# A change to a kernel

A Trainium2 kernel in Tile for eight cores. Each change is traced through the code before it is run; then its result is given, and at the end why.

## The inputs

From the reference program:

~~~python
kernel_name = 'mk_metaformer_d1_conv_nchw512_r4_dc0041'
~~~

The reference program's inputs, by name, type and shape, before any split over the cores:

~~~text
x: bfloat16 [16, 128, 28, 28]
L0_conv_dw_w: bfloat16 [128, 1, 3, 3]
L0_conv_dw_b: bfloat16 [128]
L0_conv_bn1_g: bfloat16 [128]
L0_conv_bn1_b: bfloat16 [128]
L0_conv_bn1_m: bfloat16 [128]
L0_conv_bn1_v: bfloat16 [128]
L0_conv_pw_w: bfloat16 [128, 128, 1, 1]
L0_conv_pw_b: bfloat16 [128]
L0_conv_bn2_g: bfloat16 [128]
L0_conv_bn2_b: bfloat16 [128]
L0_conv_bn2_m: bfloat16 [128]
L0_conv_bn2_v: bfloat16 [128]
L0_ffn_Wr: bfloat16 [128, 8]
L0_ffn_W1: bfloat16 [8, 128, 512]
L0_ffn_b1: bfloat16 [8, 512]
L0_ffn_W2: bfloat16 [8, 512, 128]
L0_ffn_b2: bfloat16 [8, 128]
~~~

## The kernel

This version passes the check below.

~~~python
import numpy as np
import ml_dtypes
from concourse import bass, mybir
from concourse.libnrt import get_dma_mask_from_physical, logical_to_physical_core_id, CoreAddress
F32 = mybir.dt.float32
BF = mybir.dt.bfloat16
U32 = mybir.dt.uint32
ACT = mybir.ActivationFunctionType
OP = mybir.AluOpType
AX = mybir.AxisListType
NCH = 16
CT = 98
KS = 24
NE = 8
D = 128
TOK = NCH * CT
CAP = 1024
ITERS = 3
KP = 32
PAY = 26
GROUPS = [list(range(8))]
def input_shard_spec():
    return {"x": (("core_a", "core_b", "hbm"), None, None, None)}
def _const_table():
    p = np.arange(128)
    cols = {}
    cols["ident"] = np.eye(128)
    cols["mean"] = np.full((128, 128), 1.0 / 128)
    cols["g8"] = (p[:, None] % 8 == p[None, :] % 8)
    cols["s16"] = (p[:, None] // 8 == np.arange(16)[None, :])
    cols["me"] = (p[:, None] % 8 == np.arange(8)[None, :])
    cols["mc4"] = ((p[:, None] // 8) % 4 == np.arange(4)[None, :])
    sel = np.zeros((128, 4, 8))
    for q in p:
        sel[q, (q // 8) // 4, q % 8] = 1
    cols["selge"] = sel.reshape(128, 32)
    cols["cent"] = np.eye(128) - 1.0 / 128
    cols["mc16"] = (p[:, None] // 8 == np.arange(16)[None, :])
    cols["io98"] = np.tile(np.arange(98.0)[None, :], (128, 1))
    off, at = {}, 0
    for k, v in cols.items():
        off[k] = (at, at + v.shape[1])
        at += v.shape[1]
    arr = np.concatenate([np.asarray(v, np.float32) for v in cols.values()], 1)
    return arr.astype(ml_dtypes.bfloat16), off
def _const32():
    p = np.arange(128)
    cols = {}
    cols["iop"] = p[:, None].astype(np.float32)
    st = np.zeros((128, ITERS, 3), np.float32)
    for k in range(ITERS):
        for i in range(3):
            st[:, k, i] = (i + 1) * 4.0 ** -(k + 1)
    cols["step"] = st.reshape(128, -1)
    cols["ident"] = np.eye(128)
    cols["g8"] = (p[:, None] % 8 == p[None, :] % 8)
    cols["g8m"] = (p[:, None] % 8 == p[None, :] % 8) / 128.0
    cols["mc16"] = (p[:, None] // 8 == np.arange(16)[None, :])
    cols["io16"] = np.tile(np.arange(16.0)[None, :], (128, 1))
    off, at = {}, 0
    for k, v in cols.items():
        off[k] = (at, at + v.shape[1])
        at += v.shape[1]
    return np.concatenate([np.asarray(v, np.float32) for v in cols.values()], 1), off
def kernel(tc, ins, outs):
    nc = tc.nc
    E = mybir.EngineType
    with tc.sbuf_pool(name="cst", bufs=1) as cst, tc.sbuf_pool(name="wk", bufs=1) as wk, \
            tc.sbuf_pool(name="rot", bufs=4) as rot, tc.psum_pool(name="ps", bufs=2) as ps:
        with tc.manual_schedule(engines={E.PE, E.DVE, E.Activation, E.Pool}):
            _body(tc, nc, ins, outs[0], cst, wk, rot, ps)
def _body(tc, nc, ins, out, cst, wk, rot, ps):
    PE, DV, AC, PO = nc.tensor, nc.vector, nc.scalar, nc.gpsimd
    x_d = ins["x"]
    cb_np, cbo = _const_table()
    cf_np, cfo = _const32()
    cb_d = nc.inline_tensor(cb_np, name="cb_table")
    cf_d = nc.inline_tensor(cf_np, name="cf_table")
    def bo():
        return ps.tile([128, 512], F32, name="o", bufs=3)
    def bh():
        return ps.tile([128, 512], F32, name="h", bufs=3)
    def by():
        return ps.tile([128, 512], F32, name="y", bufs=2)
    x_sb = wk.tile([128, 2, 784], BF, name="x_sb")
    cb = cst.tile([128, cb_np.shape[1]], BF, name="cb")
    cf = cst.tile([128, cf_np.shape[1]], F32, name="cf")
    dw = cst.tile([128, 9], BF, name="dw")
    prow = cst.tile([10, 128], BF, name="prow")
    pw = cst.tile([128, 128], BF, name="pw")
    wr = cst.tile([128, 8], BF, name="wr")
    b2r = cst.tile([128, 128], BF, name="b2r")
    w1 = cst.tile([128, NE, 512], BF, name="w1")
    w1l = cst.tile([128, NE, 512], BF, name="w1l")
    w1p = cst.tile([128, NE, 512], BF, name="w1p")
    w2 = cst.tile([128, NE, 4, 128], BF, name="w2")
    names = ["bn1_v", "bn2_v", "bn1_g", "bn2_g", "dw_b", "bn1_m", "bn1_b", "pw_b", "bn2_m", "bn2_b"]
    def row(eng, n):
        i = names.index(n)
        eng.dma_start(out=prow[i:i + 1, :], in_=ins["L0_conv_" + n][:].unsqueeze(0))
    nc.sync.dma_start(out=x_sb[:, 0, :], in_=x_d[0].rearrange("c h w -> c (h w)"))
    AC.dma_start(out=cb[:], in_=cb_d[:])
    PO.dma_start(out=dw[:], in_=ins["L0_conv_dw_w"][:].rearrange("c o h w -> c (o h w)"))
    nc.sync.dma_start(out=x_sb[:, 1, :], in_=x_d[1].rearrange("c h w -> c (h w)"))
    row(AC, "bn1_v")
    row(AC, "bn2_v")
    AC.preload_act_table_set("natural_log_exp_and_others")
    row(PO, "bn2_g")
    row(PO, "pw_b")
    row(PO, "bn2_m")
    for n in ["bn1_g", "dw_b", "bn1_m", "bn1_b", "bn2_b"]:
        row(nc.sync, n)
    PO.dma_start(out=pw[:], in_=ins["L0_conv_pw_w"][:].rearrange("o i h w -> o (i h w)"))
    PO.dma_start(out=wr[:], in_=ins["L0_ffn_Wr"][:])
    nc.sync.dma_start(out=cf[:], in_=cf_d[:])
    nc.sync.dma_start(out=w1[:], in_=ins["L0_ffn_W1"][:].rearrange("e d f -> d e f"))
    nc.sync.dma_start(out=w1l[0:127, :, :],
                      in_=ins["L0_ffn_W1"][:, 127, :].unsqueeze(0).to_broadcast([127, NE, 512]))
    nc.sync.dma_start(out=w1p[127:128, :, :], in_=ins["L0_ffn_b1"][:].unsqueeze(0))
    nc.sync.dma_start(out=w2[:], in_=ins["L0_ffn_W2"][:].rearrange("e (p t) d -> p e t d", t=4))
    PO.dma_start(out=b2r[:], in_=ins["L0_ffn_b2"][:].unsqueeze(0).to_broadcast([16, 8, 128]))
    def CB(k):
        return cb[:, cbo[k][0]:cbo[k][1]]
    def CF(k):
        return cf[:, cfo[k][0]:cfo[k][1]]
    wsrc = cst.tile([128, 512], BF, name="wsrc")
    DV.memset(wsrc[:], 0.0)
    eps = cst.tile([128, 4], F32, name="eps")
    DV.memset(eps[:, 0:1], 1e-6)
    DV.memset(eps[:, 1:2], 1e-5)
    DV.memset(eps[:, 2:3], float(np.float32(np.e)))
    wcf = cst.tile([128, 8], F32, name="wcf")
    wcb = cst.tile([128, 16], BF, name="wcb")
    xpad = wk.tile([128, 2, 30, 30], BF, name="xpad")
    DV.memset(xpad[:], 0.0)
    hT = [wk.tile([128, 4, 8, KP], BF, name="hT%d" % i) for i in range(3)]
    for t in hT:
        DV.memset(t[:], 0.0)
    xT = wk.tile([CT, NCH, D], BF, name="xT")
    PO.memset(xT[:, :, 127:128], 1.0)
    idxf = wk.tile([128, KP], BF, name="idxf")
    wVp = wk.tile([128, KP], BF, name="wVp")
    PO.memset(idxf[:], -1.0)
    PO.memset(wVp[:], 0.0)
    pay = wk.tile([128, PAY], F32, name="pay")
    PO.memset(pay[:, 24:26], 0.0)
    sel = cst.tile([128, NCH, CT], BF, name="sel")
    PO.tensor_copy(sel[:], CB("s16").unsqueeze(2).to_broadcast([128, NCH, CT]))
    b2c = cst.tile([128, NCH, D], BF, name="b2c")
    def w1sub(e):
        PO.tensor_tensor(w1p[0:127, e, :], w1[0:127, e, :], w1l[0:127, e, :], OP.subtract)
    prm = cst.tile([128, 10], F32, name="prm")
    P_ = {n: prm[:, i:i + 1] for i, n in enumerate(names)}
    sc = cst.tile([128, 8], F32, name="sc")
    bias1, bias2 = sc[:, 0:1], sc[:, 1:2]
    inv = sc[:, 6:8]
    inv1, inv2 = sc[:, 6:7], sc[:, 7:8]
    diag = cst.tile([128, 9, 128], BF, name="diag")
    pws = cst.tile([128, 128], BF, name="pws")
    pwt = cst.tile([128, 128], BF, name="pwt")
    h1 = wk.tile([128, 2, 784], BF, name="h1")
    am = wk.tile([128, 8], F32, name="am")
    pwm = wk.tile([128, 2, 128], BF, name="pwm")
    h2 = wk.tile([128, 2, 784], F32, name="h2")
    xcs, sqs, vps, rss, cps, pps = {}, {}, {}, {}, {}, {}
    def hs(i):
        return slice(392 * i, 392 * i + 392)
    warm = bh()
    for _ in range(7):
        PE.matmul(warm[:, 0:512], lhsT=wsrc[:, 0:128], rhs=wsrc[:], start=True, stop=True)
    def cen(i):
        xcs[i] = bo() if i < 3 else by()
        PE.matmul(xcs[i][:, 0:392], lhsT=CB("cent"), rhs=x_sb[:, i // 2, hs(i % 2)], start=True, stop=True)
    def sq(i):
        sqs[i] = rot.tile([128, 392], BF, name="sq")
        AC.activation(sqs[i][:], xcs[i][:, 0:392], ACT.Square)
    def var(i):
        vps[i] = bh()
        PE.matmul(vps[i][:, 0:392], lhsT=CB("mean"), rhs=sqs[i][:], start=True, stop=True)
    def ln(i):
        rss[i] = rot.tile([128, 392], F32, name="rs")
        AC.activation(rss[i][:], vps[i][:, 0:392], ACT.Ln, bias=eps[:, 0:1])
    def ex(i):
        AC.activation(rss[i][:], rss[i][:], ACT.Exp, scale=-0.5)
    def xhat(i):
        b, hh = divmod(i, 2)
        DV.scalar_tensor_tensor(xpad[:, b, 1 + 14 * hh:15 + 14 * hh, 1:29],
                                xcs[i][:, 0:392].rearrange("p (h w) -> p h w", w=28), inv1,
                                rss[i][:].rearrange("p (h w) -> p h w", w=28), OP.mult, OP.mult)
    def conv(i, t0=0, t1=9):
        b, hh = divmod(i, 2)
        if t0 == 0:
            cps[i] = bo()
        for t in range(t0, t1):
            dy, dx = divmod(t, 3)
            PE.matmul(cps[i][:, 0:392].rearrange("p (h w) -> p h w", w=28), lhsT=diag[:, t, :],
                      rhs=xpad[:, b, 14 * hh + dy:14 * hh + dy + 14, dx:dx + 28], start=t == 0, stop=t == 8)
    def h1e(i):
        b, hh = divmod(i, 2)
        AC.activation(h1[:, b, hs(hh)], cps[i][:, 0:392], ACT.Relu, bias=bias1)
    def max1(i):
        b, hh = divmod(i, 2)
        jk = rot.tile([128, 392], BF, name="jk1")
        DV.tensor_scalar(jk[:], h1[:, b, hs(hh)], 1.0, am[:, i - 1:i] if hh else 0.0, OP.mult, OP.max,
                         accum_out=am[:, i:i + 1])
    def mask1(b):
        DV.scalar_tensor_tensor(pwm[:, b, :], am[:, 2 * b + 1:2 * b + 2].to_broadcast([128, 128]), 4.0, pwt[:],
                                OP.is_ge, OP.mult)
    def pwc(b):
        for hh in range(2):
            i = 2 * b + hh
            pps[i] = bh()
            PE.matmul(pps[i][:, 0:392], lhsT=pwm[:, b, :], rhs=h1[:, b, hs(hh)], start=True, stop=True)
    def h2e(i):
        AC.activation(h2[:, i // 2, hs(i % 2)], pps[i][:, 0:392], ACT.Relu, bias=bias2)
    def max2(i):
        b, hh = divmod(i, 2)
        jk = rot.tile([128, 392], BF, name="jk1")
        DV.tensor_scalar(jk[:], h2[:, b, hs(hh)], 1.0, am[:, 3 + i:4 + i] if hh else 0.0, OP.mult, OP.max,
                         accum_out=am[:, 4 + i:5 + i])
    cm = wk.tile([128, 2, 128], BF, name="cm")
    wcm = wk.tile([128, 2, 16], BF, name="wcm")
    dm = wk.tile([128, 2, 128], BF, name="dm")
    def mk_(dst, src, b):
        DV.scalar_tensor_tensor(dst, am[:, 5 + 2 * b:6 + 2 * b].to_broadcast(list(dst.shape)), 0.001, src,
                                OP.is_ge, OP.mult)
    def maskw(b):
        mk_(cm[:, b, :], CB("cent"), b)
        mk_(wcm[:, b, :], wcb[:], b)
    def maskd(b):
        mk_(dm[:, b, :], CB("ident"), b)
    def dummy(tile, n, w=512):
        for _ in range(n):
            PE.matmul(tile[:, 0:w], lhsT=wsrc[:, 0:128], rhs=wsrc[:, 0:w], start=True, stop=True)
    h2h = wk.tile([128, TOK], BF, name="h2h")
    h2l = wk.tile([128, TOK], BF, name="h2l")
    ssq = wk.tile([CT, NCH], F32, name="ssq")
    rstd = wk.tile([CT, NCH], F32, name="rstd")
    LT = wk.tile([CT, NCH, 8], F32, name="LT")
    xf = x_sb[:].rearrange("p b s -> p (b s)")
    cts = {}
    tk = {}
    def hi_(eng, i):
        if eng is AC:
            AC.activation(h2h[:, hs(i)], pps[i][:, 0:392], ACT.Relu, bias=bias2)
        else:
            eng.tensor_copy(h2h[:, hs(i)], h2[:, i // 2, hs(i % 2)])
    def lo_(eng, i):
        eng.tensor_tensor(h2l[:, hs(i)], h2[:, i // 2, hs(i % 2)], h2h[:, hs(i)], OP.subtract)
    def tok_mm(q, part):
        if part == 0:
            cts[q] = bo() if q < 3 else bh()
        src = (xf, h2h, h2l)[part]
        cen_, wca = (CB("cent"), wcb) if part == 0 else (cm[:, q // 2, :], wcm[:, q // 2, :])
        for k in range(4):
            c = 4 * q + k
            sl = slice(CT * c, CT * c + CT)
            n = 8 if part == 2 else 16
            lo8 = tk["ps"][0:CT, 16 * c:16 * c + n]
            PE.matmul(cts[q][0:CT, 128 * k:128 * k + 128], lhsT=src[:, sl], rhs=cen_,
                      start=part == 0 and k == 0, stop=part == 2 and k == 3)
            if part == 0 and q < 2 or part == 1 and q >= 2:
                PE.matmul(lo8, lhsT=xf[:, sl], rhs=wcb[:], start=c % 8 == 0, stop=False)
            if part:
                PE.matmul(lo8, lhsT=src[:, sl], rhs=wca[:, 0:n], start=False, stop=part == 2 and c % 8 == 7)
    s2 = {}
    def sqa(q, acc):
        s2[q] = rot.tile([CT, 512], F32, name="s2")
        if acc:
            for k in range(4):
                AC.activation(s2[q][:, 128 * k:128 * k + 128], cts[q][0:CT, 128 * k:128 * k + 128], ACT.Square,
                              accum_out=ssq[:, 4 * q + k:4 * q + k + 1])
        else:
            AC.activation(s2[q][:], cts[q][0:CT, :], ACT.Square)
    def red(q):
        DV.tensor_reduce(ssq[:, 4 * q:4 * q + 4], s2[q][:].rearrange("p (k d) -> p k d", d=D), AX.X, OP.add)
    def rst(b):
        bs = slice(8 * b, 8 * b + 8)
        AC.activation(rstd[:, bs], ssq[:, bs], ACT.Ln, bias=eps[0:CT, 1:2], scale=1.0 / D)
        AC.activation(rstd[:, bs], rstd[:, bs], ACT.Exp, scale=-0.5)
    def ltn(b):
        bs = slice(8 * b, 8 * b + 8)
        tv = tk["ps"][0:CT, 128 * b:128 * b + 128].rearrange("p (c h e) -> p c h e", h=2, e=8)
        DV.tensor_reduce(LT[:, bs, :], tv.rearrange("p c h e -> p c e h"), AX.X, OP.add)
    def ltm(b):
        bs = slice(8 * b, 8 * b + 8)
        DV.tensor_tensor(LT[:, bs, :], LT[:, bs, :], rstd[:, bs].unsqueeze(2).to_broadcast([CT, 8, 8]), OP.mult)
    def xte(q, ks=range(4)):
        for k in ks:
            c = 4 * q + k
            AC.activation(xT[:, c, 0:127], cts[q][0:CT, 128 * k:128 * k + 127], ACT.Copy, scale=rstd[:, c:c + 1])
    def xted(q):
        for k in range(4):
            c = 4 * q + k
            DV.tensor_scalar(xT[:, c, 0:127], cts[q][0:CT, 128 * k:128 * k + 127], rstd[:, c:c + 1], None, OP.mult)
    for t in range(9):
        DV.tensor_scalar(diag[:, t, :], CB("ident"), dw[:, t:t + 1], None, OP.mult)
    cen(0)
    cen(1)
    cen(2)
    cen(3)
    sq(0)
    sq(1)
    var(0)
    var(1)
    c0 = bh()
    pp = by()
    PE.matmul(pp[:, 0:10], lhsT=prow[:], rhs=CB("ident")[0:10, 0:10], start=True, stop=True)
    PE.matmul(pp[:, 16:24], lhsT=CB("mean"), rhs=wr[:], start=True, stop=True)
    DV.tensor_copy(prm[:], pp[:, 0:10])
    tl = rot.tile([128, 2], F32, name="tl")
    ln(0)
    ln(1)
    AC.activation(tl[:], prm[:, 0:2], ACT.Ln, bias=eps[:, 1:2])
    ex(0)
    AC.activation(tl[:], tl[:], ACT.Exp, scale=-0.5)
    ex(1)
    sq(2)
    sq(3)
    DV.tensor_mul(inv, tl[:], prm[:, 2:4])
    DV.tensor_scalar(pws[:], pw[:], inv2, None, OP.mult)
    xhat(0)
    DV.tensor_sub(sc[:, 4:5], P_["dw_b"], P_["bn1_m"])
    DV.tensor_sub(sc[:, 5:6], P_["pw_b"], P_["bn2_m"])
    xhat(1)
    dummy(c0, 9)
    PE.matmul(pp[:, 128:256], lhsT=pws[:], rhs=CB("ident"), start=True, stop=True)
    cps[0] = bo()
    for t in range(3):
        PE.matmul(cps[0][:, 0:392].rearrange("p (h w) -> p h w", w=28), lhsT=diag[:, t, :],
                  rhs=xpad[:, 0, 0:14, t:t + 28], start=t == 0, stop=False)
    var(2)
    var(3)
    conv(0, 3)
    DV.scalar_tensor_tensor(bias1, sc[:, 4:5], inv1, P_["bn1_b"], OP.mult, OP.add)
    DV.scalar_tensor_tensor(bias2, sc[:, 5:6], inv2, P_["bn2_b"], OP.mult, OP.add)
    DV.tensor_copy(pwt[:], pp[:, 128:256])
    DV.tensor_sub(wcf[:], wr[:], pp[:, 16:24])
    DV.tensor_copy(wcb[:, 0:8], wcf[:])
    DV.tensor_sub(wcb[:, 8:16], wcf[:], wcb[:, 0:8])
    ln(2)
    ln(3)
    ex(2)
    ex(3)
    xhat(2)
    xhat(3)
    h1e(0)
    conv(1)
    max1(0)
    h1e(1)
    max1(1)
    mask1(0)
    conv(2)
    pwc(0)
    conv(3)
    h1e(2)
    max1(2)
    h2e(0)
    max2(0)
    h2e(1)
    max2(1)
    maskw(0)
    h1e(3)
    max1(3)
    mask1(1)
    PO.tensor_tensor(b2c[:], b2r[:].unsqueeze(1).to_broadcast([128, NCH, D]),
                     CB("s16").unsqueeze(2).to_broadcast([128, NCH, D]), OP.mult)
    w1sub(0)
    w1sub(1)
    hi_(PO, 0)
    lo_(PO, 0)
    hi_(PO, 1)
    lo_(PO, 1)
    w1sub(2)
    tk["ps"] = by()
    tok_mm(0, 0)
    tok_mm(1, 0)
    tok_mm(2, 0)
    pwc(1)
    h2e(2)
    h2e(3)
    max2(2)
    tok_mm(3, 0)
    tok_mm(0, 1)
    tok_mm(1, 1)
    tok_mm(0, 2)
    tok_mm(1, 2)
    hi_(AC, 3)
    max2(3)
    maskw(1)
    hi_(PO, 2)
    lo_(PO, 2)
    lo_(DV, 3)
    w1sub(3)
    w1sub(4)
    w1sub(5)
    w1sub(6)
    w1sub(7)
    tok_mm(2, 1)
    tok_mm(3, 1)
    tok_mm(2, 2)
    tok_mm(3, 2)
    sqa(0, True)
    sqa(1, True)
    rst(0)
    maskd(0)
    maskd(1)
    xted(0)
    ltn(0)
    ltm(0)
    ltn(1)
    sqa(2, False)
    red(2)
    sqa(3, True)
    rst(1)
    ltm(1)
    l_ps = by()
    dmy = bh()
    dummy(dmy, 6)
    PE.transpose(l_ps[:, 0:CT], LT[:].rearrange("p c e -> p (c e)"), CF("ident")[0:CT, 0:CT])
    dummy(dmy, 9)
    xte(1)
    L = wk.tile([128, CT], F32, name="L")
    V, S = pay[:, 0:24], pay[:, 24:25]
    idx = wk.tile([128, KS], U32, name="idx")
    nv0 = wk.tile([128, 1], F32, name="nv0")
    cur = l_ps[:, 0:CT]
    for r in range(3):
        v8 = V[:, 8 * r:8 * r + 8]
        DV.max(v8, cur)
        if r == 0:
            DV.tensor_scalar(nv0[:], V[:, 0:1], -1.0, None, OP.mult)
        if r < 2:
            nxt = rot.tile([128, CT], F32, name="lrep")
            DV.match_replace(nxt[:], v8, cur, -3.0e38)
        DV.max_index(idx[:, 8 * r:8 * r + 8], v8, cur)
        if r < 2:
            cur = nxt[:]
    eL = wk.tile([128, CT], F32, name="eL")
    eV = wk.tile([128, KS], F32, name="eV")
    AC.activation(eL[:], l_ps[:, 0:CT], ACT.Exp, bias=nv0[:], accum_out=S)
    AC.copy(L[:], l_ps[:, 0:CT])
    xte(2)
    AC.activation(eV[:], V, ACT.Exp, bias=nv0[:])
    G = wk.tile([128, 8, PAY], F32, name="G")
    with tc.collective(replica_groups=GROUPS, shared_outs=[G[:]], sems=1) as cc:
        inc = cc.remote_dma_broadcast_einops(G[:], pay[:], remote_sem=cc.sems[0], repeat="R p f -> S p R f")
        cc.wait_inc(cc.sems[0], inc, acquire=[G[:]])
    GV = G[:, :, 0:24]
    AC.preload_act_table_set("gelu_and_others")
    xte(3)
    DV.tensor_copy(idxf[:, 0:KS], idx[:])
    R = wk.tile([128, NE, KS], BF, name="R")
    DV.tensor_tensor(R[:], idxf[:, 0:KS].unsqueeze(1).to_broadcast([128, NE, KS]),
                     CB("me").unsqueeze(2).to_broadcast([128, NE, KS]), OP.mult)
    ix4 = wk.tile([128, 4, KP], BF, name="ix4")
    DV.tensor_tensor(ix4[:], idxf[:].unsqueeze(1).to_broadcast([128, 4, KP]),
                     CB("mc4").unsqueeze(2).to_broadcast([128, 4, KP]), OP.mult)
    Pm = wk.tile([CT, NCH, NE * KS], BF, name="Pm")
    X = wk.tile([128, NE, NCH, KS], BF, name="X")
    ibs, xss = {}, {}
    def ib(j):
        ibs[j] = bo()
        for k in range(2):
            PE.matmul(ibs[j][0:CT, 192 * k:192 * k + 192], lhsT=sel[:, 2 * j + k, :],
                      rhs=R[:].rearrange("p e k -> p (e k)"), start=True, stop=True)
    def pm(j):
        DV.tensor_scalar(Pm[:, 2 * j:2 * j + 2, :].rearrange("p c s -> p (c s)"), ibs[j][0:CT, 0:384],
                         CF("iop")[0:CT, :], None, OP.is_equal)
    def xs(j):
        xss[j] = bh() if j % 2 else by()
        for k in range(2):
            PE.matmul(xss[j][:, 192 * k:192 * k + 192], lhsT=xT[:, 2 * j + k, :], rhs=Pm[:, 2 * j + k, :],
                      start=True, stop=True)
    def xe(j):
        AC.copy(X[:, :, 2 * j:2 * j + 2, :].rearrange("p e c k -> p c e k"),
                xss[j][:, 0:384].rearrange("p (c e k) -> p c e k", c=2, e=NE))
    PT = wk.tile([128, 32, CT], BF, name="PT")
    def ptb(j):
        PO.tensor_scalar(PT[:, j, :], CB("io98"), icol[:, j:j + 1], None, OP.is_equal)
    icol = wk.tile([128, 32], F32, name="icol")
    ic_ps = bh()
    ib(0)
    ib(1)
    ib(2)
    PE.matmul(ic_ps[:, 0:32], lhsT=ix4[:].rearrange("p c k -> p (c k)"), rhs=CB("selge"), start=True, stop=True)
    ib(3)
    pm(0)
    DV.tensor_copy(icol[:], ic_ps[:, 0:32])
    pm(1)
    ib(4)
    pm(2)
    xs(0)
    xe(0)
    ib(5)
    pm(3)
    for j in range(1, 4):
        xs(j)
        xe(j)
    st = {}
    def pre_a():
        m78 = wk.tile([128, 2], F32, name="m78")
        DV.tensor_reduce(m78[:], G[:, :, 7:9].rearrange("p r k -> p k r"), AX.X, OP.add)
        st["b_ps"] = bo()
        PE.matmul(st["b_ps"][:, 0:2], lhsT=CF("g8m"), rhs=m78[:], start=True, stop=True)
    def pre_b():
        mm = wk.tile([128, 2], F32, name="mm")
        gg = wk.tile([128, 2], F32, name="gg")
        DV.tensor_copy(mm[:], st["b_ps"][:, 0:2])
        DV.tensor_scalar(gg[:, 1:2], mm[:, 0:1], mm[:, 1:2], 1.9, OP.subtract, OP.mult)
        DV.scalar_tensor_tensor(gg[:, 0:1], gg[:, 1:2], -1.3 / 1.9, mm[:, 0:1], OP.mult, OP.add)
        steps = wk.tile([128, ITERS, 3], F32, name="steps")
        DV.tensor_scalar(steps[:].rearrange("p k i -> p (k i)"), CF("step"), gg[:, 1:2], None, OP.mult)
        st.update(steps=steps, lo=gg[:, 0:1])
    def count_v(k):
        cn = rot.tile([128, 3], BF, name="cn")
        for i in range(3):
            jk = rot.tile([128, 8, KS], BF, name="jk")
            DV.scalar_tensor_tensor(jk[:], GV, st["lo"],
                                    st["steps"][:, k, i:i + 1].unsqueeze(2).to_broadcast([128, 8, KS]),
                                    OP.subtract, OP.is_ge, accum_out=cn[:, i:i + 1])
        st["cn"] = cn
    def count_p(n=3, pad=0):
        st["n_ps"] = bo()
        for _ in range(pad):
            PE.matmul(st["n_ps"][:, 128:512], lhsT=wsrc[:, 0:128], rhs=wsrc[:, 0:384], start=True, stop=True)
        PE.matmul(st["n_ps"][:, 0:n], lhsT=CB("g8"), rhs=st["cn"][:, 0:n], start=True, stop=True)
    def update(k):
        jn = rot.tile([128, 4], F32, name="jn")
        lo2 = rot.tile([128, 1], F32, name="lo2")
        DV.tensor_scalar(jn[:, 0:3], st["n_ps"][:, 0:3], CAP - 0.5, 0.0, OP.is_ge, OP.add, accum_out=jn[:, 3:4])
        DV.scalar_tensor_tensor(lo2[:], jn[:, 3:4], st["steps"][:, k, 0:1], st["lo"], OP.mult, OP.add)
        st["lo"] = lo2[:]
    def gmax_v():
        gm = wk.tile([128, 1], F32, name="gm")
        gmx = wk.tile([128, 16], BF, name="gmx")
        DV.tensor_reduce(gm[:], G[:, :, 0:1], AX.XY, OP.max)
        DV.tensor_scalar(gmx[:], CB("mc16"), gm[:], None, OP.mult)
        st["gmx"] = gmx
    def gmax_p():
        st["g_ps"] = bo()
        PE.matmul(st["g_ps"][:, 0:16], lhsT=CB("g8"), rhs=st["gmx"][:], start=True, stop=True)
    def pre_e():
        ng = wk.tile([128, 1], F32, name="ng")
        m9 = wk.tile([128, 9], F32, name="m9")
        e8 = wk.tile([128, 9], F32, name="e8")
        DV.tensor_reduce(ng[:], st["g_ps"][:, 0:16], AX.X, OP.max)
        DV.tensor_scalar(m9[:, 0:8], G[:, :, 0:1].squeeze(2), ng[:], None, OP.subtract)
        DV.tensor_scalar(m9[:, 8:9], V[:, 0:1], ng[:], None, OP.subtract)
        PO.tensor_tensor(e8[:], eps[:, 2:3].to_broadcast([128, 9]), m9[:], OP.pow)
        st.update(e8=e8)
    def z_v():
        e8 = st["e8"]
        zr = wk.tile([128, 8], F32, name="zr")
        zp = wk.tile([128, 1], F32, name="zp")
        zh = wk.tile([128, 2], BF, name="zh")
        DV.scalar_tensor_tensor(zr[:], e8[:, 0:8], 1.0, G[:, :, 24:25].squeeze(2), OP.mult, OP.mult, accum_out=zp[:])
        DV.tensor_copy(zh[:, 0:1], zp[:])
        DV.tensor_sub(zh[:, 1:2], zp[:], zh[:, 0:1])
        st["zh"] = zh
    def z_p():
        st["z_ps"] = bo()
        PE.matmul(st["z_ps"][:, 0:2], lhsT=CB("g8"), rhs=st["zh"][:], start=True, stop=True)
    eVf = wk.tile([128, KS], F32, name="eVf")
    eLf = wk.tile([128, CT], F32, name="eLf")
    def z_e():
        fz = wk.tile([128, 2], F32, name="fz")
        DV.tensor_reduce(fz[:, 0:1], st["z_ps"][:, 0:2], AX.X, OP.add)
        DV.reciprocal(fz[:, 0:1], fz[:, 0:1])
        DV.tensor_mul(fz[:, 1:2], fz[:, 0:1], st["e8"][:, 8:9])
        DV.tensor_scalar(eVf[:], eV[:], fz[:, 1:2], None, OP.mult)
        DV.tensor_scalar(eLf[:], eL[:], fz[:, 1:2], None, OP.mult)
    Dg = wk.tile([128, 8, KS], F32, name="Dg")
    DVl = wk.tile([128, KS], F32, name="DVl")
    DLl = wk.tile([128, CT], F32, name="DLl")
    s16 = wk.tile([128, 16], F32, name="s16")
    def fin_a():
        w = st["steps"][:, ITERS - 1, 0:1]
        Qv = wk.tile([128, 8, KS], F32, name="Qv")
        q8 = wk.tile([128, 8], F32, name="q8")
        qx = wk.tile([128, 16, 8], F32, name="qx")
        DV.tensor_scalar(Dg[:], GV, st["lo"], None, OP.subtract)
        DV.scalar_tensor_tensor(Qv[:], Dg[:], w, Dg[:], OP.is_lt, OP.mult)
        DV.max(q8[:], Qv[:].rearrange("p r k -> p (r k)"))
        DV.tensor_tensor(qx[:], q8[:].unsqueeze(1).to_broadcast([128, 16, 8]),
                         CF("mc16").unsqueeze(2).to_broadcast([128, 16, 8]), OP.mult)
        st["qx"] = qx
        cn = rot.tile([128, 3], BF, name="cn")
        jk = rot.tile([128, 8, KS], BF, name="jk")
        DV.tensor_scalar(jk[:], Dg[:], w, 0.0, OP.is_ge, OP.add, accum_out=cn[:, 0:1])
        st["cn"] = cn
    def fin_p():
        st["q_ps"] = bo()
        PE.matmul(st["q_ps"][:, 0:128], lhsT=CF("g8"), rhs=st["qx"][:].rearrange("p c i -> p (c i)"),
                  start=True, stop=True)
        count_p(1)
    def fin_b():
        q2 = wk.tile([128, 128], F32, name="q2")
        mi = wk.tile([128, 1], F32, name="mi")
        th = wk.tile([128, 1], F32, name="th")
        thr = wk.tile([128, 1], F32, name="thr")
        qp = st["q_ps"][:, 0:128]
        DV.max(s16[:, 0:8], qp)
        DV.tensor_scalar(DVl[:], V, st["lo"], None, OP.subtract)
        DV.match_replace(q2[:], s16[:, 0:8], qp, -3.0e38)
        DV.tensor_scalar(mi[:], st["n_ps"][:, 0:1], -1.0, CAP - 1.0, OP.mult, OP.add)
        DV.max(s16[:, 8:16], q2[:])
        DV.tensor_scalar(DLl[:], L[:], st["lo"], None, OP.subtract)
        jp = wk.tile([128, 16], F32, name="jp")
        DV.scalar_tensor_tensor(jp[:], CF("io16"), mi[:], s16[:], OP.is_equal, OP.mult, accum_out=th[:])
        DV.scalar_tensor_tensor(thr[:], st["steps"][:, ITERS - 1, 0:1], -1e-6, th[:], OP.mult, OP.add)
        st["thr"] = thr
    PTw = wk.tile([128, 32, CT], BF, name="PTw")
    wd = wk.tile([128, CT], BF, name="wd")
    wcol = wk.tile([128, 32], F32, name="wcol")
    def weights():
        thr = st["thr"]
        DV.scalar_tensor_tensor(wVp[:, 0:KS], DVl[:], thr[:], eVf[:], OP.is_ge, OP.mult)
        wv4 = wk.tile([128, 4, KP], BF, name="wv4")
        DV.tensor_tensor(wv4[:], wVp[:].unsqueeze(1).to_broadcast([128, 4, KP]),
                         CB("mc4").unsqueeze(2).to_broadcast([128, 4, KP]), OP.mult)
        st["wv4"] = wv4
        DV.scalar_tensor_tensor(wd[:], DLl[:], thr[:], eLf[:], OP.is_ge, OP.mult)
    def weights_p():
        wc_ps = bo()
        PE.matmul(wc_ps[:, 0:32], lhsT=st["wv4"][:].rearrange("p c k -> p (c k)"), rhs=CB("selge"),
                  start=True, stop=True)
        DV.tensor_copy(wcol[:], wc_ps[:, 0:32])
    def ptw(eng, g, lo=0, hi=8):
        a, b = 8 * g + lo, 8 * g + hi
        eng.tensor_tensor(PTw[:, a:b, :], PT[:, a:b, :],
                          wcol[:, a:b].unsqueeze(2).to_broadcast([128, hi - lo, CT]), OP.mult)
    Y = wk.tile([128, 4, NE, D], BF, name="Y")
    yps = {}
    def ffn1(u):
        hf, e = divmod(u, NE)
        h = hT[u % 3]
        for pr in range(2):
            hp = bh()
            for k in range(2):
                ft = 2 * pr + k
                PE.matmul(hp[:, 256 * k:256 * k + 192], lhsT=w1p[:, e, :].rearrange("d (p t) -> d p t", t=4)[:, :, ft],
                          rhs=X[:, e, 8 * hf:8 * hf + 8, :].rearrange("p c k -> p (c k)"), start=True, stop=True)
            AC.activation(h[:, 2 * pr:2 * pr + 2, :, 0:KS],
                          hp[:].rearrange("p (t s) -> p t s", t=2)[:, :, 0:192].rearrange(
                              "p t (c k) -> p t c k", k=KS), ACT.Gelu)
    def ffn2(u):
        hf, e = divmod(u, NE)
        h = hT[u % 3]
        yps[u] = by()
        for g in range(2):
            for ft in range(4):
                PE.matmul(yps[u][:, 128 * g:128 * g + 128],
                          lhsT=h[:, ft, 4 * g:4 * g + 4, :].rearrange("p c k -> p (c k)"),
                          rhs=w2[:, e, ft, :], start=ft == 0, stop=ft == 3)
    def yev(u, eng):
        hf, e = divmod(u, NE)
        o_, i_ = Y[:, 2 * hf:2 * hf + 2, e, :], yps[u][:, 0:256].rearrange("p (g d) -> p g d", d=D)
        if eng is DV:
            DV.tensor_copy(o_, i_)
        else:
            AC.copy(o_, i_)
    ob = wk.tile([128, TOK], BF, name="ob")
    cps_ = {}
    def comb_t(hf, g):
        if (hf, g) == (1, 1):
            cps_[3] = [bh(), bh(), by(), by()]
        elif g == 0:
            cps_[2 * hf] = [bo(), bo(), bo(), bh()]
            cps_[2 * hf + 1] = cps_[2 * hf]
        for si, src in enumerate((xf, h2h)):
            for c4 in range(4):
                c = 8 * hf + 4 * g + c4
                PE.matmul(cps_[2 * hf + g][c4][:, 98 * g:98 * g + 98], lhsT=dm[:, hf, :] if si else CB("ident"),
                          rhs=src[:, CT * c:CT * c + CT], start=si == 0, stop=False)
    def comb_b(hf, g):
        for c4 in range(4):
            PE.matmul(cps_[2 * hf + g][c4][:, 98 * g:98 * g + 98], lhsT=b2c[:, 8 * hf + 4 * g + c4, :], rhs=wd[:],
                      start=False, stop=False)
    def comb_y(hf, g):
        for e in range(NE):
            for c4 in range(4):
                rs = slice(32 * c4, 32 * c4 + 32)
                PE.matmul(cps_[2 * hf + g][c4][:, 98 * g:98 * g + 98], lhsT=Y[rs, 2 * hf + g, e, :],
                          rhs=PTw[rs, 8 * (2 * hf + g) + e, :], start=False,
                          stop=e == NE - 1, tile_position=(32 * c4, 0))
    def comb_o(hf, g):
        for c4 in range(4):
            c = 8 * hf + 4 * g + c4
            o_, i_ = ob[:, CT * c:CT * c + CT], cps_[2 * hf + g][c4][:, 98 * g:98 * g + 98]
            if c4 < 2:
                DV.tensor_copy(o_, i_)
            else:
                AC.copy(o_, i_)
    def gx(j):
        xs(j)
        xe(j)
    def dpt(j):
        DV.tensor_scalar(PT[:, j, :], CB("io98"), icol[:, j:j + 1], None, OP.is_equal)
    for j in range(12):
        ptb(j)
    pre_a()
    pm(4)
    pre_b()
    count_v(0)
    gmax_v()
    P_, A_, B_ = {}, {}, {}
    P_[0] = [lambda: count_p(3, 3), lambda: pm(5), lambda: update(0), lambda: count_v(1)]
    A_[0] = [lambda: ib(6), gmax_p, pre_e]
    A_[0] += [lambda j=j: ptb(j) for j in range(12, 24)]
    B_[0] = [lambda: gx(4)]
    A_[1] = [lambda: ib(7)]
    B_[1] = [lambda: count_p(3, 2), lambda: pm(6), lambda: update(1), lambda: count_v(2)]
    B_[2] = [lambda: gx(5)]
    A_[3] = [lambda: count_p(3, 1), lambda: pm(7), lambda: update(2), fin_a, z_v]
    B_[3] = [lambda: gx(6)]
    B_[4] = [lambda: gx(7)]
    A_[5] = [z_p, z_e]
    B_[5] = [fin_p, fin_b, weights]
    B_[7] = [weights_p, lambda: ptw(PO, 1, 4, 8), lambda: ptw(DV, 0), lambda: ptw(DV, 1, 0, 4)]
    B_[7] += [lambda j=j: ptb(j) for j in range(24, 28)]
    B_[8] = [lambda: comb_t(0, 0)]
    B_[9] = [lambda: comb_b(0, 0), lambda: comb_y(0, 0), lambda: comb_o(0, 0), lambda: comb_t(0, 1),
             lambda: comb_b(0, 1), lambda: comb_y(0, 1), lambda: comb_o(0, 1)]
    B_[11] = [lambda j=j: dpt(j) for j in range(28, 32)]
    B_[11] += [lambda: ptw(DV, 2, 0, 4), lambda: ptw(PO, 2, 4, 8), lambda: ptw(DV, 3)]
    B_[14] = [lambda: comb_t(1, 0), lambda: comb_b(1, 0)]
    dvy = {7, 8, 9, 10, 11, 12, 14}
    ffn1(0)
    for u in range(16):
        for f in P_.get(u, []):
            f()
        if u + 1 < 16:
            ffn1(u + 1)
        for f in A_.get(u, []):
            f()
        if u:
            yev(u - 1, DV if u - 1 in dvy else AC)
        ffn2(u)
        for f in B_.get(u, []):
            f()
    yev(15, AC)
    comb_y(1, 0)
    comb_t(1, 1)
    comb_b(1, 1)
    comb_o(1, 0)
    comb_y(1, 1)
    comb_o(1, 1)
    recv = wk.tile([128, 8, TOK], BF, name="recv")
    pid = nc.sync.partition_id()
    with tc.collective(replica_groups=GROUPS, shared_outs=[recv[:]], sems=4) as cc:
        for pc in range(4):
            hf, q = divmod(pc, 2)
            hs_ = slice(392 * pc, 392 * pc + 392)
            for arm in tc.SwitchCoreId([mybir.EngineType.Pool], n=128):
                rank = arm.logical % 8
                p0 = logical_to_physical_core_id(arm.logical - rank, arm.node_id_4)
                dst = CoreAddress.from_physical(p0)
                mask = get_dma_mask_from_physical(int(arm) % 128, p0)
                cc.remote_dma(recv[:, rank, hs_], ob[:, hs_], remote_sem=cc.sems[pc], pid=dst.pnc,
                              routing_id=dst.rid, dma_engine_mask=mask)
                if rank == 0:
                    tot = 0
                    for r in range(8):
                        pr = logical_to_physical_core_id(arm.logical + r, arm.node_id_4)
                        tot += bin(get_dma_mask_from_physical(pr, p0)).count("1")
                    cc.wait_inc(cc.sems[pc], tot, acquire=[recv[:, :, hs_]])
            nc.sync.dma_start(out=out[hf:16:2].rearrange("r c h w -> c r (h w)")[:, :, 392 * q:392 * q + 392],
                              in_=recv[:, :, hs_], cond=pid == 0)
~~~

## The check

Each version is built for the chip and then run in the instruction-level simulator with its race detector on. The run must end, and the outputs must be finite and agree with the reference within bounds. A version can fail by a data race, a semaphore race, a deadlock, NaN or inf, wrong values, a read of memory that it has not written, or a refusal by the build. The simulator fills memory that was never written with NaN and refuses most reads of bytes that still belong to an earlier tile. Tile gives a tile its slot at its first write; tiles of one tag take their slots in the order in which the code first writes them, while other ready work may be reordered; a deadlock over slots is found when the kernel is built.

## Change 1, to the kernel above

~~~diff
--- before.py
+++ after.py
@@ -27,12 +27,12 @@
     cols["ident"] = np.eye(128)
     cols["mean"] = np.full((128, 128), 1.0 / 128)
     cols["g8"] = (p[:, None] % 8 == p[None, :] % 8)
-    cols["s16"] = (p[:, None] // 8 == np.arange(16)[None, :])
+    chunk = 4 * (p // 8 % 4) + p // 32
+    cols["s16"] = (chunk[:, None] == np.arange(16)[None, :])
     cols["me"] = (p[:, None] % 8 == np.arange(8)[None, :])
-    cols["mc4"] = ((p[:, None] // 8) % 4 == np.arange(4)[None, :])
+    cols["mc4"] = (chunk[:, None] % 4 == np.arange(4)[None, :])
     sel = np.zeros((128, 4, 8))
-    for q in p:
-        sel[q, (q // 8) // 4, q % 8] = 1
+    sel[p, chunk // 4, p % 8] = 1
     cols["selge"] = sel.reshape(128, 32)
     cols["cent"] = np.eye(128) - 1.0 / 128
     cols["mc16"] = (p[:, None] // 8 == np.arange(16)[None, :])
@@ -227,8 +227,16 @@
     def maskw(b):
         mk_(cm[:, b, :], CB("cent"), b)
         mk_(wcm[:, b, :], wcb[:], b)
+    mkc = wk.tile([128, 2], F32, name="mkc")
     def maskd(b):
+        DV.tensor_scalar(mkc[:, b:b + 1], am[:, 5 + 2 * b:6 + 2 * b], 0.001, None, OP.is_ge)
         mk_(dm[:, b, :], CB("ident"), b)
+    t32 = wk.tile([128, 4, 2, CT], F32, name="t32")
+    def resid(q):
+        b, hh = divmod(q, 2)
+        sl = slice(392 * hh, 392 * hh + 196)
+        DV.scalar_tensor_tensor(t32[:, q, :, :].rearrange("p c j -> p (c j)"), h2[:, b, sl], mkc[:, b:b + 1],
+                                x_sb[:, b, sl], OP.mult, OP.add)
     def dummy(tile, n, w=512):
         for _ in range(n):
             PE.matmul(tile[:, 0:w], lhsT=wsrc[:, 0:128], rhs=wsrc[:, 0:w], start=True, stop=True)
@@ -237,6 +245,7 @@
     ssq = wk.tile([CT, NCH], F32, name="ssq")
     rstd = wk.tile([CT, NCH], F32, name="rstd")
     LT = wk.tile([CT, NCH, 8], F32, name="LT")
+    LP = wk.tile([CT, 4, 4, 8], F32, name="LP")
     xf = x_sb[:].rearrange("p b s -> p (b s)")
     cts = {}
     tk = {}
@@ -284,7 +293,10 @@
         DV.tensor_reduce(LT[:, bs, :], tv.rearrange("p c h e -> p c e h"), AX.X, OP.add)
     def ltm(b):
         bs = slice(8 * b, 8 * b + 8)
-        DV.tensor_tensor(LT[:, bs, :], LT[:, bs, :], rstd[:, bs].unsqueeze(2).to_broadcast([CT, 8, 8]), OP.mult)
+        DV.tensor_tensor(LP[:, :, 2 * b:2 * b + 2, :].rearrange("p r q e -> p q r e"),
+                         LT[:, bs, :].rearrange("p (q r) e -> p q r e", r=4),
+                         rstd[:, bs].rearrange("p (q r) -> p q r", r=4).unsqueeze(3).to_broadcast([CT, 2, 4, 8]),
+                         OP.mult)
     def xte(q, ks=range(4)):
         for k in ks:
             c = 4 * q + k
@@ -405,6 +417,8 @@
     rst(0)
     maskd(0)
     maskd(1)
+    for q in range(4):
+        resid(q)
     xted(0)
     ltn(0)
     ltm(0)
@@ -417,7 +431,7 @@
     l_ps = by()
     dmy = bh()
     dummy(dmy, 6)
-    PE.transpose(l_ps[:, 0:CT], LT[:].rearrange("p c e -> p (c e)"), CF("ident")[0:CT, 0:CT])
+    PE.transpose(l_ps[:, 0:CT], LP[:].rearrange("p r q e -> p (r q e)"), CF("ident")[0:CT, 0:CT])
     dummy(dmy, 9)
     xte(1)
     L = wk.tile([128, CT], F32, name="L")
@@ -459,44 +473,54 @@
     Pm = wk.tile([CT, NCH, NE * KS], BF, name="Pm")
     X = wk.tile([128, NE, NCH, KS], BF, name="X")
     ibs, xss = {}, {}
-    def ib(j):
-        ibs[j] = bo()
+    def cks(j):
+        return [4 * (j // 2) + j % 2 + 2 * k for k in range(2)]
+    def pmv(j):
+        return Pm[:, 4 * (j // 2):4 * (j // 2) + 4, :].rearrange("p (k b) s -> p k b s", b=2)[:, :, j % 2, :]
+    def ib2(q):
+        for j in (2 * q, 2 * q + 1):
+            ibs[j] = bo()
         for k in range(2):
-            PE.matmul(ibs[j][0:CT, 192 * k:192 * k + 192], lhsT=sel[:, 2 * j + k, :],
-                      rhs=R[:].rearrange("p e k -> p (e k)"), start=True, stop=True)
+            for j in (2 * q, 2 * q + 1):
+                c = cks(j)[k]
+                rs = slice(32 * (c % 4), 32 * (c % 4) + 32)
+                PE.matmul(ibs[j][0:CT, 192 * k:192 * k + 192], lhsT=sel[rs, c, :],
+                          rhs=R[rs, :, :].rearrange("p e k -> p (e k)"), start=True, stop=True,
+                          tile_position=(32 * (c % 4), 0))
     def pm(j):
-        DV.tensor_scalar(Pm[:, 2 * j:2 * j + 2, :].rearrange("p c s -> p (c s)"), ibs[j][0:CT, 0:384],
+        DV.tensor_scalar(pmv(j), ibs[j][0:CT, 0:384].rearrange("p (k s) -> p k s", k=2),
                          CF("iop")[0:CT, :], None, OP.is_equal)
     def xs(j):
         xss[j] = bh() if j % 2 else by()
-        for k in range(2):
-            PE.matmul(xss[j][:, 192 * k:192 * k + 192], lhsT=xT[:, 2 * j + k, :], rhs=Pm[:, 2 * j + k, :],
+        for k, c in enumerate(cks(j)):
+            PE.matmul(xss[j][:, 192 * k:192 * k + 192], lhsT=xT[:, c, :], rhs=Pm[:, c, :],
                       start=True, stop=True)
     def xe(j):
-        AC.copy(X[:, :, 2 * j:2 * j + 2, :].rearrange("p e c k -> p c e k"),
-                xss[j][:, 0:384].rearrange("p (c e k) -> p c e k", c=2, e=NE))
+        q, par = divmod(j, 2)
+        AC.copy(X[:, :, 4 * q:4 * q + 4, :].rearrange("p e (k b) s -> p k b e s", b=2)[:, :, par, :, :],
+                xss[j][:, 0:384].rearrange("p (k e s) -> p k e s", k=2, e=NE))
     PT = wk.tile([128, 32, CT], BF, name="PT")
     def ptb(j):
         PO.tensor_scalar(PT[:, j, :], CB("io98"), icol[:, j:j + 1], None, OP.is_equal)
     icol = wk.tile([128, 32], F32, name="icol")
     ic_ps = bh()
-    ib(0)
-    ib(1)
-    ib(2)
+    ib2(0)
     PE.matmul(ic_ps[:, 0:32], lhsT=ix4[:].rearrange("p c k -> p (c k)"), rhs=CB("selge"), start=True, stop=True)
-    ib(3)
     pm(0)
     DV.tensor_copy(icol[:], ic_ps[:, 0:32])
+    ib2(1)
     pm(1)
-    ib(4)
-    pm(2)
     xs(0)
     xe(0)
-    ib(5)
+    pm(2)
+    xs(1)
+    xe(1)
+    ib2(2)
     pm(3)
-    for j in range(1, 4):
-        xs(j)
-        xe(j)
+    xs(2)
+    xe(2)
+    xs(3)
+    xe(3)
     st = {}
     def pre_a():
         m78 = wk.tile([128, 2], F32, name="m78")
@@ -662,34 +686,36 @@
             AC.copy(o_, i_)
     ob = wk.tile([128, TOK], BF, name="ob")
     cps_ = {}
-    def comb_t(hf, g):
+    def comb_a(hf, g):
         if (hf, g) == (1, 1):
             cps_[3] = [bh(), bh(), by(), by()]
         elif g == 0:
             cps_[2 * hf] = [bo(), bo(), bo(), bh()]
             cps_[2 * hf + 1] = cps_[2 * hf]
+    def comb_t(hf, g):
         for si, src in enumerate((xf, h2h)):
-            for c4 in range(4):
+            for c4 in range(2, 4):
                 c = 8 * hf + 4 * g + c4
                 PE.matmul(cps_[2 * hf + g][c4][:, 98 * g:98 * g + 98], lhsT=dm[:, hf, :] if si else CB("ident"),
                           rhs=src[:, CT * c:CT * c + CT], start=si == 0, stop=False)
-    def comb_b(hf, g):
+    def comb_y(hf, g):
         for c4 in range(4):
-            PE.matmul(cps_[2 * hf + g][c4][:, 98 * g:98 * g + 98], lhsT=b2c[:, 8 * hf + 4 * g + c4, :], rhs=wd[:],
-                      start=False, stop=False)
-    def comb_y(hf, g):
+            c, rs = 8 * hf + 4 * g + c4, slice(32 * c4, 32 * c4 + 32)
+            PE.matmul(cps_[2 * hf + g][c4][:, 98 * g:98 * g + 98], lhsT=b2c[rs, c, :], rhs=wd[rs, :],
+                      start=c4 < 2, stop=False, tile_position=(32 * c4, 0))
         for e in range(NE):
             for c4 in range(4):
                 rs = slice(32 * c4, 32 * c4 + 32)
                 PE.matmul(cps_[2 * hf + g][c4][:, 98 * g:98 * g + 98], lhsT=Y[rs, 2 * hf + g, e, :],
                           rhs=PTw[rs, 8 * (2 * hf + g) + e, :], start=False,
                           stop=e == NE - 1, tile_position=(32 * c4, 0))
-    def comb_o(hf, g):
+    def comb_o(hf, g, n=1):
         for c4 in range(4):
             c = 8 * hf + 4 * g + c4
-            o_, i_ = ob[:, CT * c:CT * c + CT], cps_[2 * hf + g][c4][:, 98 * g:98 * g + 98]
+            o_ = ob[:, 784 * hf:784 * hf + 784].rearrange("p (g c j) -> p g c j", g=2, c=4)[:, g:g + n, c4, :]
+            i_ = cps_[2 * hf + g][c4][:, 98 * g:98 * g + 98 * n].rearrange("p (g j) -> p g j", j=CT)
             if c4 < 2:
-                DV.tensor_copy(o_, i_)
+                DV.tensor_tensor(o_, i_, t32[:, 2 * hf + g:2 * hf + g + n, c4, :], OP.add)
             else:
                 AC.copy(o_, i_)
     def gx(j):
@@ -706,26 +732,24 @@
     gmax_v()
     P_, A_, B_ = {}, {}, {}
     P_[0] = [lambda: count_p(3, 3), lambda: pm(5), lambda: update(0), lambda: count_v(1)]
-    A_[0] = [lambda: ib(6), gmax_p, pre_e]
+    A_[0] = [lambda: ib2(3), gmax_p, pre_e]
     A_[0] += [lambda j=j: ptb(j) for j in range(12, 24)]
     B_[0] = [lambda: gx(4)]
-    A_[1] = [lambda: ib(7)]
-    B_[1] = [lambda: count_p(3, 2), lambda: pm(6), lambda: update(1), lambda: count_v(2)]
-    B_[2] = [lambda: gx(5)]
-    A_[3] = [lambda: count_p(3, 1), lambda: pm(7), lambda: update(2), fin_a, z_v]
-    B_[3] = [lambda: gx(6)]
-    B_[4] = [lambda: gx(7)]
-    A_[5] = [z_p, z_e]
-    B_[5] = [fin_p, fin_b, weights]
-    B_[7] = [weights_p, lambda: ptw(PO, 1, 4, 8), lambda: ptw(DV, 0), lambda: ptw(DV, 1, 0, 4)]
-    B_[7] += [lambda j=j: ptb(j) for j in range(24, 28)]
-    B_[8] = [lambda: comb_t(0, 0)]
-    B_[9] = [lambda: comb_b(0, 0), lambda: comb_y(0, 0), lambda: comb_o(0, 0), lambda: comb_t(0, 1),
-             lambda: comb_b(0, 1), lambda: comb_y(0, 1), lambda: comb_o(0, 1)]
-    B_[11] = [lambda j=j: dpt(j) for j in range(28, 32)]
-    B_[11] += [lambda: ptw(DV, 2, 0, 4), lambda: ptw(PO, 2, 4, 8), lambda: ptw(DV, 3)]
-    B_[14] = [lambda: comb_t(1, 0), lambda: comb_b(1, 0)]
-    dvy = {7, 8, 9, 10, 11, 12, 14}
+    A_[1] = [count_p, lambda: pm(6), lambda: update(1), lambda: count_v(2)]
+    B_[1] = [lambda: gx(5)]
+    A_[2] = [count_p, lambda: pm(7), lambda: update(2), fin_a, z_v]
+    B_[2] = [lambda: gx(6)]
+    B_[3] = [lambda: gx(7)]
+    P_[4] = [fin_p, z_p, z_e, fin_b, weights]
+    B_[5] = [weights_p, lambda: ptw(PO, 1, 4, 8), lambda: ptw(DV, 0), lambda: ptw(DV, 1, 0, 4)]
+    B_[5] += [lambda j=j: ptb(j) for j in range(24, 28)]
+    A_[9] = [lambda: comb_a(0, 0), lambda: comb_t(0, 0), lambda: comb_y(0, 0), lambda: comb_t(0, 1),
+             lambda: comb_y(0, 1), lambda: comb_o(0, 0, 2)]
+    B_[9] = [lambda j=j: dpt(j) for j in range(28, 32)]
+    B_[9] += [lambda: ptw(DV, 2, 0, 4), lambda: ptw(PO, 2, 4, 8)]
+    B_[11] = [lambda: ptw(DV, 3)]
+    B_[14] = [lambda: comb_a(1, 0), lambda: comb_t(1, 0)]
+    dvy = {6, 7, 8, 10, 11, 12, 14}
     ffn1(0)
     for u in range(16):
         for f in P_.get(u, []):
@@ -741,17 +765,18 @@
             f()
     yev(15, AC)
     comb_y(1, 0)
+    comb_o(1, 0)
+    comb_a(1, 1)
     comb_t(1, 1)
-    comb_b(1, 1)
-    comb_o(1, 0)
     comb_y(1, 1)
     comb_o(1, 1)
     recv = wk.tile([128, 8, TOK], BF, name="recv")
     pid = nc.sync.partition_id()
-    with tc.collective(replica_groups=GROUPS, shared_outs=[recv[:]], sems=4) as cc:
-        for pc in range(4):
-            hf, q = divmod(pc, 2)
-            hs_ = slice(392 * pc, 392 * pc + 392)
+    pieces = [(0, 784), (784, 392), (1176, 392)]
+    with tc.collective(replica_groups=GROUPS, shared_outs=[recv[:]], sems=len(pieces)) as cc:
+        for pc, (at, n) in enumerate(pieces):
+            hf, q = divmod(at, 784)
+            hs_ = slice(at, at + n)
             for arm in tc.SwitchCoreId([mybir.EngineType.Pool], n=128):
                 rank = arm.logical % 8
                 p0 = logical_to_physical_core_id(arm.logical - rank, arm.node_id_4)
@@ -765,5 +790,5 @@
                         pr = logical_to_physical_core_id(arm.logical + r, arm.node_id_4)
                         tot += bin(get_dma_mask_from_physical(pr, p0)).count("1")
                     cc.wait_inc(cc.sems[pc], tot, acquire=[recv[:, :, hs_]])
-            nc.sync.dma_start(out=out[hf:16:2].rearrange("r c h w -> c r (h w)")[:, :, 392 * q:392 * q + 392],
+            nc.sync.dma_start(out=out[hf:16:2].rearrange("r c h w -> c r (h w)")[:, :, q:q + n],
                               in_=recv[:, :, hs_], cond=pid == 0)
~~~

### Trace

Step 1. Hunks in order.
- `_const_table`: `chunk = 4*(p//8%4)+p//32` now drives `s16`, `mc4` and `sel`; `me`, `g8` and `mc16` stay.
- `mkc`, `t32`, `resid(q)`: new SBUF, VectorE ops after `maskd(1)`.
- `LP`, `ltm`, the transpose: a new logit row order.
- `ib2`, `cks`, `pmv`, `xs`, `xe`: index matmuls as 32-row tiles into tag `o`, chunks regrouped.
- Startup order of `ib2`/`pm`/`xs`/`xe`.
- `comb_a`, `comb_t`, `comb_y`, `comb_o`: bias matmuls become row tiles, half the residual leaves PSUM, start flags change.
- Tables `P_`, `A_`, `B_`, `dvy`; the tail order.
- Output pieces: three with `sems=3`.

Step 2. Does the partition order agree everywhere? `ltm` writes `LP[:, r, q, e]` from chunk `4q+r`, so after the transpose p = 32r+8q+e. Then `chunk` = 4*(p//8%4)+p//32 = 4q+r. For p=0 it is 0, for p=40 (r=1, q=1) it is 5, for p=127 it is 15. `ltm(0)` fills q 0..1 and `ltm(1)` fills q 2..3, so all of `LP` is written before `PE.transpose` reads it. Shapes are [98,2,4,8] on every operand. The expert index is still p%8, which `g8` and `me` use. `mc16` only spreads the p//8 groups over distinct columns, so any order serves.

Step 3. Do `icol` and `wcol` keep their meaning? `mc4` gives chunk%4 = p//32 and `selge` gives column (chunk//4)*8+e. The output row is 32*(chunk%4)+k, as `PTw[rs, 8*(2*hf+g)+e, :]` expects. The vectorised `sel[p, chunk // 4, p % 8] = 1` sets one entry per row. This holds.

Step 4. `resid`: q=0 takes columns 0..195 of batch 0 and q=3 takes 392..587 of batch 1, which are chunks 4q and 4q+1. All of `h2` is written by `h2e(0..3)`, and `mkc[:, b:b+1]` is written in `maskd(b)` just before. `comb_o` reads `t32[:, 2*hf+g : .. +n, c4, :]` only for c4<2. It is a PSUM input plus an SBUF input, so only one tensor input comes from PSUM. Growth is 3136+512+8 bytes, which is small.

Step 5. Are the regrouped chunks consistent? `cks(0)`=[0,2], `cks(1)`=[1,3], `cks(7)`=[13,15]. `pmv(j)` selects 4q+2k+par, the same chunks; `xe` writes X at the same (k, par). `pm(0)` precedes `xs(0)` and `pm(1)` precedes `xs(1)`; `gx(4)`..`gx(7)` follow `pm(4)`..`pm(7)`. X for chunks 8..15 is complete at `B_[3]`, before `ffn1(8)`.

Step 6. Do the `o` slots (3) close in a cycle? `ib2(0)` takes the slots of `cts` 0 and 1, whose readers `xted(0)` and `xte(1)` are already issued. `ib2(1)` takes the `cts[2]` slot and that of `ibs[0]`, read by `pm(0)` earlier. `ib2(2)` needs `pm(1)` and `pm(2)`, both earlier on VectorE. `b_ps` needs `pm(3)`; the first `n_ps` needs `pm(4)`; `ib2(3)` needs `pre_b` and `pm(5)`; `g_ps` needs `update(0)`. In `A_[1]` `count_p` follows `pre_e`; in `A_[2]` it follows `pm(6)`. `P_[4]` holds `q_ps`, `n_ps` and `z_ps`: three slots, all earlier tenants read. `comb_a(0,0)` takes three `o` after `wc_ps` is copied. Every needed reader precedes the new write in the code, so no cycle appears.

Step 7. Tags `h` and `y`: at `B_[0]` `yps[0]` and `xss[4]` fill the two `y` slots, and `xe(4)` frees one and `yev(0)` the other. In the tail `cps_[3]` takes two `h` beside the one of `cps_[2]`, and two `y` after `yev(14)` and `yev(15)`. These fit.

Step 8. Accumulation in the combination: for c4<2 the bias matmul has `start=c4 < 2`; for c4≥2 `comb_t` starts. With g=1 in the same bank for hf=0, the second start clears written bits over the bank, but `comb_y(0,0)` is finished by then and the data stays; the Trainium skill's PSUM page says bits, not data, are cleared. `b2c[rs, c, :]` holds all nonzero rows of chunk c, since p//32 = c%4 = c4. Each bank c4 receives row tile c4 only, plus full-array matmuls. `yev(7)` precedes `A_[9]`, and PT 28..31 come in `B_[9]` before `ptw(DV, 3)`.

Step 9. Pieces: `divmod(1176, 784)` gives (1, 392), so the slice is 392..783; (0,784) covers batch 0 whole. Three semaphores, one per piece. This agrees.

Step 10. Which banks do the row tiles of `ib2` write? For q=0 the issue order is:
- k=0, j=0: c=0, `tile_position` (0,0), `ibs[0]` columns 0..191;
- k=0, j=1: c=1, (32,0), `ibs[1]` columns 0..191;
- k=1, j=0: c=2, (64,0), `ibs[0]` columns 192..383;
- k=1, j=1: c=3, (96,0), `ibs[1]` columns 192..383.

`ibs[j]` is [128,512] fp32, one 2 KiB bank. So row tiles 0 and 2 both write bank `ibs[0]`, partitions 0..97, and row tiles 1 and 3 both write `ibs[1]`. The same holds for `ib2(3)`: c=12 and 14 in one bank.

Step 11. Does anything order c=0 against c=2? Both are on TensorE with no reader between: `pm(0)` comes after all four. Only the queue orders them. The Trainium skill's TensorE page describes matmuls in different row groups as running concurrently, starts about 4 ns apart, while 192 columns take at least 80 ns. One matmul between the two does not cover that span. The PSUM page states that different row tiles may not access one bank at the same time, that software must synchronise them, and that a collision is raised even at disjoint columns. Disjoint column halves therefore do not close the question. Tile gives two TensorE instructions queue order only, which does not suffice across row tiles.

Step 12. Did the old `ib` share the hazard? It used all 128 rows, so its two writes to one bank shared one tile and queue order served. `comb_y` keeps a bank per row tile. The conflict is new with `ib2`.

Step 13. Weighing: the index arithmetic, slots, start flags and output pieces all close. The one open fault is `ib2`, where unordered row tiles write one bank, met first in `ib2(0)`. The doubt is whether the detector treats the interleaved bank order as enough; the printed rules do not. The forecast is a PSUM bank conflict reported as a data race.

Verdict before the run: it fails with a data race (chance of passing: 30 in 100).

### Result

The version failed with a data race.

~~~text
concourse.bass_interp.WorkerRaceCondition: Worker process crashed during simulation: 1 (exit code 1), 2 (exit code 1), 3 (exit code 1), 4 (exit code 1), 5 (exit code 1), 6 (exit code 1), 7 (exit code 1), 8 (exit code 1)
Worker 1 raised bass_rust.PsumBankConflict: PSUM bank conflict (core 0): PE WRITE(o_575) and the earlier PE WRITE(o_575) both use PSUM bank 5, partitions 0-31, and nothing orders them: the earlier instruction is PE instruction #359 and engine PE is only synchronized with PE instructions through #339. PSUM collision: two Tensor Engine matmuls from different row tiles (stationary operands at SBUF partitions 0 and 64, tiling mode 32x128) write the same PSUM bank quadrant (partitions 0-97 and 0-97) without ordering. The PE array runs different row tiles of one tiling mode concurrently; on trn2 thi [cut]
Prior Instruction I-577 :  PE Matmult wait:S[DVE_88]>=75 out=[dt.float32@o_575_set:[[512, 98], [1, 192]]] in=[dt.bfloat16@R_566_set:[[192, 32], [1, 192]], dt.bfloat16@sel_167_set:[[1568, 32], [1, 98]]] start_tensor_calc=True stop_tensor_calc=True tile_size=(32, 128) tile_position=(0, 0) ldweights=False  layer=timed_kernel
Current Instruction I-579 :  PE Matmult out=[dt.float32@o_575_set+192:[[512, 98], [1, 192]]] in=[dt.bfloat16@R_566_set+12288:[[192, 32], [1, 192]], dt.bfloat16@sel_167_set+100548:[[1568, 32], [1, 98]]] start_tensor_calc=True stop_tensor_calc=True tile_size=(32, 128) tile_position=(64, 0) ldweights=False  update:S[PE_88]+=12 layer=timed_kernel
Prior Instruction Traceback:
File "kernel.py", line 71, in kernel
_body(tc, nc, ins, outs[0], cst, wk, rot, ps)
File "kernel.py", line 507, in _body
ib2(0)
File "kernel.py", line 487, in ib2
PE.matmul(ibs[j][0:CT, 192 * k:192 * k + 192], lhsT=sel[rs, c, :],
E
~~~

## Trying a fix

Steps 10 and 11 found it. `o_575` is the bank of `ibs[0]`; I-577 is c=0 at `tile_position=(0, 0)`, I-579 is c=2 at (64, 0), offset 192. `ib2` pairs these chunks through `cks`. With only queue order between the writes, each bank needs one row tile, so chunks c and c+4 must share it.

~~~diff
--- before.py
+++ after.py
@@ -475,7 +475,7 @@
     ibs, xss = {}, {}
     def cks(j):
-        return [4 * (j // 2) + j % 2 + 2 * k for k in range(2)]
+        return [8 * (j // 4) + j % 4 + 4 * k for k in range(2)]
     def pmv(j):
-        return Pm[:, 4 * (j // 2):4 * (j // 2) + 4, :].rearrange("p (k b) s -> p k b s", b=2)[:, :, j % 2, :]
+        return Pm[:, 8 * (j // 4):8 * (j // 4) + 8, :].rearrange("p (k b) s -> p k b s", b=4)[:, :, j % 4, :]
     def ib2(q):
         for j in (2 * q, 2 * q + 1):
@@ -497,6 +497,6 @@
                       start=True, stop=True)
     def xe(j):
-        q, par = divmod(j, 2)
-        AC.copy(X[:, :, 4 * q:4 * q + 4, :].rearrange("p e (k b) s -> p k b e s", b=2)[:, :, par, :, :],
+        m, par = divmod(j, 4)
+        AC.copy(X[:, :, 8 * m:8 * m + 8, :].rearrange("p e (k b) s -> p k b e s", b=4)[:, :, par, :, :],
                 xss[j][:, 0:384].rearrange("p (k e s) -> p k e s", k=2, e=NE))
     PT = wk.tile([128, 32, CT], BF, name="PT")
~~~

`cks(0)` becomes [0, 4] and `cks(1)` [1, 5], so both matmuls into `ibs[j]` use row tile j % 4 and queue order suffices. Groups 0..3 still cover chunks 0..7, before `ffn1(0)`, and 4..7 cover 8..15. Slots and counts stay as they were. `pmv` and `xe` select the same pairs. What remains is a fault later in the run, in the combination or the output pieces, that this one hid; those were recounted without finding one. Chance of passing: 84 in 100.

The patched version passed the check.

The run confirms that one row tile per bank satisfies the detector and that the regrouped values agree; the patched version was not run on a chip. The patch cures the fault. "chunks c and c+4 must share it" is too strong: any two chunks equal modulo 4 would do. Each `ib2` call now uses two row tiles instead of four. `comb_y` already keeps one row tile per bank.

## Why change 1 failed

The deciding rule stands on the Trainium skill's PSUM page: different row tiles may not access one bank at the same time, and software must order them. It does not turn on columns, so disjoint columns do not help; here both writes cover partitions 0-97 of the bank, so they share its quadrants. Before the change every `ib` matmul used all 128 rows, so no second row tile existed. A chip would be harmed: the page reports error 1004 for such writes at four or more fp32 columns, and these have 192.

The trace in hindsight. Steps 10 and 11 decided it, and they hold on the order of writes and on the rule. Step 11 stretches one citation: the PSUM page's collisions at disjoint columns within a whole bank were measured between two different engines, while for row tiles it is the bank-wide rule that decides. The result settles the doubt left in step 13: one matmul for the other bank in between does not count as order. The failing run stopped in `ib2(0)`, so the like conflicts of the later `ib2` calls were never reached. The patched version passed with the slot order of step 6 unchanged, and no second fault showed.

To carry over. When full-height matmuls are split into row tiles, list for every PSUM bank the row tiles that write it; two different ones that write the same quadrant of the bank with nothing but queue order between them can collide, even at disjoint columns.
